# A change to a kernel

A Trainium2 kernel in raw Bass. Each change is traced through the code before it is run; then its result is given, and at the end why.

## The inputs

From the reference program:

~~~python
kernel_name = 'mk_prb_d1_jaxref_r8_286d53'
~~~

The reference program's inputs, by name, type and shape:

~~~text
L0_attn_hidden_states: float32 [2, 1024, 256]
L0_attn_Wq: float32 [256, 2048]
L0_attn_Wk: float32 [256, 512]
L0_attn_Wv: float32 [256, 512]
L0_attn_Wo: float32 [2048, 256]
L0_ffn_Wg: float32 [256, 8]
L0_ffn_w1: float32 [8, 256, 1024]
L0_ffn_w2: float32 [8, 1024, 256]
~~~

## The kernel

This version passes the check below. Parts that the changes do not touch are left out, as marked.

~~~python
import numpy as np
import concourse.bass as bass
from concourse import mybir
from contextlib import ExitStack
F32 = mybir.dt.float32
BF16 = mybir.dt.bfloat16
I32 = mybir.dt.int32
ALU = mybir.AluOpType
ACT = mybir.ActivationFunctionType
AX = mybir.AxisListType
P = 128
B, N, HID = 2, 1024, 256
H, KV, D = 16, 4, 128
GROUPS = H // KV
HD = GROUPS * D
KC = HID // P
CH = N // P
TILES = B * CH
TOK = B * N
QKV = HD + 2 * D
FF, E, TOP_K = 1024, 8, 2
FC = FF // P
CAP = -(-5 * TOK * TOP_K // (4 * E))
ST = CAP // P
SLOTS = E * CAP
HALF = CAP // 2
EPS = 1e-5
GATE_NORM = 16.0
# ... lines 29 to 34 stand in the diff
C_SIN = C_COS + CH * (D // 2)
C_NSIN = C_SIN + CH * (D // 2)
C_RANK = C_NSIN + CH * (D // 2)
C_BASE = C_RANK + E
C_ALL = C_BASE + E
def constants():
    j, i = np.arange(P)[:, None], np.arange(P)[None, :]
    c = np.zeros((P, C_ALL), np.float32)
    c[:, C_ID:C_ID + P] = j == i
    c[:, C_CUM:C_CUM + P] = (j <= i) / GATE_NORM
    c[:, C_STRICT:C_STRICT + P] = j < i
    c[:, C_ONES:C_ONES + P] = 1.0
    c[:, C_MIN:C_MIN + P] = np.where(j <= i, 3e38, 0.0)
    inv = (1.0 / np.float32(10000.0) ** (np.arange(0, D, 2, dtype=np.float32) / np.float32(D))).astype(np.float32)
    angle = (np.arange(N, dtype=np.float32)[:, None] * inv[None, :]).reshape(CH, P, D // 2).transpose(1, 0, 2)
    c[:, C_COS:C_SIN] = np.cos(angle).reshape(P, -1)
    c[:, C_SIN:C_NSIN] = np.sin(angle).reshape(P, -1)
    c[:, C_NSIN:C_RANK] = -np.sin(angle).reshape(P, -1)
    c[:, C_RANK:C_BASE] = E - np.arange(E)
    c[:, C_BASE:C_ALL] = CAP * np.arange(E)
    m = np.zeros((P, 2 * P), np.float32)
    m[:, 0:P] = j == i
    m[:, P:] = np.where(i <= j, 0.0, -BIG)
    return c, m
class Chain:
    def __init__(self, eng, sem, base):
        self.eng, self.sem, self.base, self.n = eng, sem, base, 0
    def __call__(self, ins):
        self.n += 1
        ins.then_inc(self.sem, 1)
        self.eng.wait_ge(self.sem, self.base + self.n)
def build(nc, x, wq, wkv, wo, wg, w1, w2, const, constb, out):
    ctx = ExitStack()
    with ctx:
# ... lines 69 to 80 left out
        wg_sb = sb("wg_sb", [P, KC, E])
# ... lines 82 to 93 left out
        psS = ctx.enter_context(nc.psum_tensor("psS", [P, 2, 1024], F32))
        psR = ctx.enter_context(nc.psum_tensor("psR", [P, 2, 512], F32))
# ... lines 96 to 99 left out
        rank = cst[:, C_RANK:C_RANK + E].unsqueeze(1).broadcast_to([P, TILES, E])
        ebase = cst[:, C_BASE:C_BASE + E].unsqueeze(1).broadcast_to([P, TILES, E])
# ... lines 102 to 111 left out
        small = [take(TILES * E).rearrange("p (t e) -> p t e", t=TILES) for _ in range(12)]
        tot_a = take(2 * TILES * E).rearrange("p (t e) -> p t e", e=E)
        tot_b = take(2 * TILES * E).rearrange("p (t e) -> p t e", e=E)
# ... lines 115 to 132 left out
        with nc.Block() as block:
# ... lines 134 to 173 left out
            def _(pe):
# ... lines 175 to 186 left out
                for t in range(TILES):
                    for k in range(KC):
                        last = pe.matmul(psM[:, t * E:(t + 1) * E], xnT[:, k, t * P:(t + 1) * P], wg_sb[:, k, :],
# ... lines 190 to 193 left out
                pe.matmul(psM[:, 256:256 + TILES * E], cst[:, C_STRICT:C_STRICT + P], picked, start=True, stop=True)
                pe.matmul(psM[:, 384:384 + TILES * E], cst[:, C_ONES:C_ONES + P], picked, start=True, stop=True)\
                  .then_inc(s_pos, 1)
            @block.vector
            def _(dve):
                ch = Chain(dve, s_a, 0)
# ... lines 200 to 214 left out
                ch(dve.tensor_copy(lg, psM[:, 0:TILES * E].rearrange("p (t e) -> p t e", e=E)))
                ch(dve.tensor_reduce(m1, lg, AX.X, ALU.max))
                dve.tensor_tensor(dl, lg, wide(m1, E), ALU.subtract).then_inc(s_dl, 1)
                ch(dve.tensor_tensor(eq, lg, wide(m1, E), ALU.is_equal))
                ch(dve.tensor_tensor(tmp, eq, rank, ALU.mult))
                ch(dve.tensor_reduce(t1, tmp, AX.X, ALU.max))
                ch(dve.tensor_tensor(oh1, tmp, wide(t1, E), ALU.is_equal))
                ch(dve.scalar_tensor_tensor(out=lg2, in0=oh1, scalar=-BIG, in1=lg, op0=ALU.mult, op1=ALU.add))
                ch(dve.tensor_reduce(m2, lg2, AX.X, ALU.max))
                ch(dve.tensor_tensor(eq, lg2, wide(m2, E), ALU.is_equal))
                ch(dve.tensor_tensor(tmp, eq, rank, ALU.mult))
                ch(dve.tensor_reduce(t2, tmp, AX.X, ALU.max))
                ch(dve.tensor_tensor(oh2, tmp, wide(t2, E), ALU.is_equal))
# ... lines 228 to 236 left out
                ch(dve.tensor_copy(tot_a[:, TILES:, :], psM[:, 384:512].rearrange("p (t e) -> p t e", e=E)))
# ... lines 238 to 242 left out
                ch(dve.tensor_tensor(slot, psM[:, 256:384].rearrange("p (t e) -> p t e", e=E),
# ... lines 244 to 262 left out
        w2_sb = take(2 * FC * HID).rearrange("p (s f d) -> p s f d", s=2, f=FC)
        xd = take(2 * ST * HID).rearrange("p (s t d) -> p s t d", s=2, t=ST)
        xdT = take(KC * CAP).rearrange("p (k n) -> p k n", k=KC)
        hT = take(FC * CAP).rearrange("p (f n) -> p f n", f=FC)
# ... lines 267 to 269 left out
        s_xd = [sem(f"s_xd_{s}") for s in range(2)]
        s_xt = sem("s_xt")
        s_xdT = sem("s_xdT")
        s_h = sem("s_h")
        s_hT = sem("s_hT")
        s_y = sem("s_y")
        s_yd = sem("s_yd")
        s_ys = sem("s_ys")
        XT = 3
        YT = 3
        XD_DEPS = 1
        xd_v = xdisp.rearrange("(e t p) d -> e p t d", e=E, p=P)
        yd_v = ydisp.rearrange("(e t p) d -> e p t d", e=E, p=P)
        with nc.Block() as block:
            @block.sync
            def _(sp):
                for s in range(2):
                    sp.dma_start(xd[:, s, :, :], xd_v[s]).then_inc(s_xd[s], 16)
                    sp.dma_start(w1_sb[:, s, :, :], w1[s]).then_inc(s_w1[s], 16)
                    sp.dma_start(w2_sb[:, s, :, :], w2[s]).then_inc(s_w2[s], 16)
                with sp.Fori(1, E // 2) as i:
                    for s in range(2):
                        e = 2 * i + s
                        sp.wait_ge(s_y, (e - 1) * YT)
                        sp.dma_start(xd[:, s, :, :], xd_v[bass.ds(e, 1)]).then_inc(s_xd[s], 16)
                        sp.dma_start(w1_sb[:, s, :, :], w1[bass.ds(e, 1)]).then_inc(s_w1[s], 16)
                        sp.dma_start(w2_sb[:, s, :, :], w2[bass.ds(e, 1)]).then_inc(s_w2[s], 16)
            @block.tensor
            def _(pe):
                with pe.Fori(0, E // 2) as i:
                    for s in range(2):
# ... lines 301 to 316 stand in the diff
                                                     w1_sb[:, s, k, f * P:(f + 1) * P],
# ... lines 318 to 327 stand in the diff
                                    last = pe.matmul(bank[:, (t % 2) * HID:(t % 2 + 1) * HID],
                                                     hT[:, f, t * P:(t + 1) * P], w2_sb[:, s, f, :],
                                                     start=f == 0, stop=f == FC - 1)
# ... lines 331 to 336 stand in the diff
                        for j in range(XT):
                            nt = min(2, ST - 2 * j)
                            dve.wait_ge(s_xt, e * XT + j + 1)
                            dve.tensor_copy(
                                xdT[:, :, 2 * j * P:(2 * j + nt) * P].rearrange("p k (t n) -> p t k n", n=P),
                                psR[:, j % 2, 0:nt * KC * P].rearrange("p (t k n) -> p t k n", k=KC, n=P))\
                               .then_inc(s_xdT, 1)
                        for f in range(FC):
                            dve.wait_ge(s_h, e * FC + f + 1)
                            dve.tensor_scalar(hT[:, f, :].rearrange("p (n c) -> p n c", n=2),
                                              psS[:, f % 2, :].rearrange("p (n c) -> p n c", n=2)[:, :, 0:HALF],
# ... lines 348 to 366 stand in the diff
        qk_exp = take((GROUPS + 1) * D).rearrange("p (h d) -> p h d", d=D)
        qk_soft = take((GROUPS + 1) * D).rearrange("p (h d) -> p h d", d=D)
        rope_a = take((GROUPS + 1) * D).rearrange("p (h d) -> p h d", d=D)
        rope_b = take((GROUPS + 1) * D).rearrange("p (h d) -> p h d", d=D)
        qk_rot = take((GROUPS + 1) * D).rearrange("p (h d) -> p h d", d=D)
        nmx = take(8)
        den = take(8)
        rden = take(8)
        kabs = take(D)
        kex = take(D)
        kln = take(D)
        klog = take(D)
        dec_p = take(P)
        dec_n = take(P)
        edge = take(2 * 8).rearrange("p (s k) -> p s k", s=2)
        qT = take(2 * HD).rearrange("p (s n) -> p s n", s=2)
        kT = take(N)
        v_sb = take(CH * D).rearrange("p (c d) -> p c d", d=D)
        qdT = take(2 * HD).rearrange("p (s n) -> p s n", s=2)
        kdT = take(P)
        kd = take(P)
        am = take(2 * HD).rearrange("p (s n) -> p s n", s=2)
        state = take(2 * D).rearrange("p (s n) -> p s n", s=2)
        state_sum = take(D)
        state_raw = take(D)
        prob = take(2 * N).rearrange("p (s n) -> p s n", s=2)
        hmx = take(GROUPS * 2)
        hden = take(GROUPS * 2)
        hrec = take(GROUPS * 2)
        pT = take(CH * HD).rearrange("p (c h q) -> p c h q", c=CH, h=GROUPS)
        oT = take(HD)
# ... lines 398 to 403 left out
        xst_ready = sem("xst_ready")
        qproj = sem("qproj")
        kvproj = sem("kvproj")
        kmax_ready = sem("kmax_ready")
        qmax_ready = sem("qmax_ready")
        raw_ready_qk = sem("raw_ready_qk")
        v_ready = sem("v_ready")
        kln_ready = sem("kln_ready")
        kden_ready = sem("kden_ready")
        qden_ready = sem("qden_ready")
        klog_ready = sem("klog_ready")
        rden_ready = sem("rden_ready")
        soft_ready = sem("soft_ready")
        rot_ready = sem("rot_ready")
        rfill = sem("rfill")
        dec_ready = sem("dec_ready")
        qT_ready = sem("qT_ready")
        kT_ready = sem("kT_ready")
        qdT_ready = sem("qdT_ready")
        kdT_ready = sem("kdT_ready")
        kd_ready = sem("kd_ready")
        am_ready = sem("am_ready")
        raw_ready = sem("raw_ready")
        state_ready = sem("state_ready")
        scored = sem("scored")
        hmax_ready = sem("hmax_ready")
        exped = sem("exped")
        hrec_ready = sem("hrec_ready")
        scaled = sem("scaled")
        pT_act = sem("pT_act")
        pT_dve = sem("pT_dve")
        pv_done = sem("pv_done")
        oT_ready = sem("oT_ready")
        acc_done = sem("acc_done")
        act_own = sem("act_own")
        pool_own = sem("pool_own")
        dve_own = sem("dve_own")
        turns = []
        def list_prep(p):
            turns.extend((what, p) for what in ("cum", "qrot", "krot", "qsoft", "ksoft"))
        def list_linear(p):
            turns.append(("att", p))
            if p < CH - 1:
                turns.append(("kd", p))
        list_prep(0)
        list_linear(0)
        turns.append(("outer", 0))
        for c in range(CH):
            if c:
                turns.append(("out", c - 1))
            for h in range(GROUPS):
                if c >= 4:
                    turns.append(("pa", c * GROUPS + h - 4 * GROUPS))
                turns.append(("pd", c * GROUPS + h))
                if h == 0 and c + 1 < CH:
                    list_prep(c + 1)
                if h == 1 and c + 1 < CH:
                    list_linear(c + 1)
            if c + 1 < CH - 1:
                turns.append(("outer", c + 1))
        turns.append(("out", CH - 1))
        RT = len(turns)
        assert RT % 2 == 0
        READ_BY = {"cum": (dec_ready, CH), "qrot": (qT_ready, CH), "krot": (kT_ready, CH), "qsoft": (qdT_ready, CH),
                   "ksoft": (kdT_ready, CH), "att": (am_ready, CH), "kd": (kd_ready, CH - 1),
                   "outer": (raw_ready, CH - 1), "pa": (pT_act, 4 * GROUPS), "pd": (pT_dve, CH * GROUPS),
                   "out": (acc_done, CH)}
# ... lines 471 to 515 stand in the diff
                        last.then_inc(rfill, 1)
                        r = begin("ksoft", p)
# ... lines 518 to 540 stand in the diff
                            k1 = min(k0 + 512, keys - P)
                            pe.matmul(psS[:, h % 2, k0:k1], q, kT[:, k0:k1], start=True, stop=True)
                        own = psS[:, h % 2, keys - P:keys]
                        pe.matmul(own, q, kT[:, keys - P:keys], start=True, stop=False)
                        last = pe.matmul(own, identb, causalb, start=False, stop=True)
# ... lines 546 to 552 stand in the diff
                            for kb in range(4):
                                last = pe.transpose(r[:, kb * P:(kb + 1) * P], prob[:, h % 2, kb * P:(kb + 1) * P], ident)
                            last.then_inc(rfill, 1)
                            k0 = 4
                        r = begin("pd", n)
                        for kb in range(k0, c + 1):
                            last = pe.transpose(r[:, (kb - k0) * P:(kb - k0 + 1) * P],
                                                prob[:, h % 2, kb * P:(kb + 1) * P], ident)
                        last.then_inc(rfill, 1)
# ... lines 562 to 582 stand in the diff
                                             wo_sb[:, bass.ds(kv, 1), h, :],
                                             start=h == 0, stop=h == GROUPS - 1)
                        last.then_inc(rfill, 1)
                    project(0)
                    turn_over(0)
                    linear(0)
                    outer(0)
                    for c in range(CH):
                        if c + 1 < CH:
                            project(c + 1)
                        score(c, 0)
                        score(c, 1)
                        if c:
                            outputs(c - 1)
                        turn_probs(c, 0)
                        score(c, 2)
                        if c + 1 < CH:
                            turn_over(c + 1)
                        turn_probs(c, 1)
                        score(c, 3)
                        if c + 1 < CH:
                            linear(c + 1)
                        turn_probs(c, 2)
                        turn_probs(c, 3)
                        if c + 1 < CH - 1:
                            outer(c + 1)
                        values(c)
# ... lines 610 to 635 stand in the diff
                            last = act.activation(qk_exp[:, h, :], psM[:, h * D:(h + 1) * D], ACT.Exp,
                                                  bias=nmx[:, h:h + 1], accum_out=den[:, h:h + 1])
                        last.then_inc(qden_ready, 1)
                    def decays(p):
# ... lines 640 to 669 stand in the diff
                    def columns(c, h):
# ... lines 671 to 684 stand in the diff
                    decays(0)
                    rotated(0)
                    turned_keys(0)
                    for c in range(CH):
                        more = c + 1 < CH
                        if more:
                            read_kv(c + 1)
                        exps(c, 0)
                        if more:
                            read_q(c + 1)
                        exps(c, 1)
                        columns(c, 0)
                        exps(c, 2)
                        if more:
                            decays(c + 1)
                            rotated(c + 1)
                        columns(c, 1)
                        exps(c, 3)
                        if more:
                            turned_keys(c + 1)
                        columns(c, 2)
                        columns(c, 3)
                        read_out(c)
                    assert own.n == 3 * CH
# ... lines 709 to 752 stand in the diff
                        filled(dve, g, "ksoft", p)
                        dve.tensor_tensor(kdT, bank("ksoft", p)[:, 0:P], dec_n, ALU.mult).then_inc(kdT_ready, 1)
                    def masked(p):
                        filled(dve, g, "att", p)
                        dve.tensor_tensor(am[:, p % 2, :].rearrange("p (h t) -> p h t", t=P),
                                          bank("att", p).rearrange("p (h t) -> p h t", t=P), causal_min,
                                          ALU.min).then_inc(am_ready, 1)
                    def add_state(p):
                        if p == CH - 1:
                            return
                        filled(dve, g, "outer", p)
                        m = bank("outer", p)[:, 0:D]
                        if p:
                            own(dve.tensor_tensor(state_sum, m, state[:, p % 2, :], ALU.add))
# ... lines 767 to 796 stand in the diff
                    key_max(0)
                    query_max(0)
                    log_decay(0)
                    soft_sums(0)
                    decayed(0)
                    masked(0)
                    add_state(0)
                    for c in range(CH):
                        more = c + 1 < CH
                        if more:
                            key_max(c + 1)
                        head_max(c, 0)
                        if more:
                            query_max(c + 1)
                        head_max(c, 1)
                        if more:
                            log_decay(c + 1)
                        head_sum(c, 0)
                        if more:
                            soft_sums(c + 1)
                        if c:
                            add_out(c - 1)
                        head_sum(c, 1)
                        columns(c, 0)
                        head_max(c, 2)
                        if more:
                            start_state(c + 1)
                            decayed(c + 1)
                        head_sum(c, 2)
                        columns(c, 1)
                        head_max(c, 3)
                        if more:
                            masked(c + 1)
                        head_sum(c, 3)
                        columns(c, 2)
                        columns(c, 3)
                        if more:
                            add_state(c + 1)
                    add_out(CH - 1)
                    assert own.n == CH - 2
            @block.gpsimd
            def _(pool):
                for k in range(TOP_K):
                    for t in range(TILES):
                        pool.indirect_dma_start(
                            out=rows[k][:, t, :], out_offset=None, in_=ydisp,
# ... lines 843 to 861 stand in the diff
                        pool.tensor_tensor(rope_b[:, :, 0:half], qk_sb[:, :, half:D], table(nsin, GROUPS + 1), ALU.mult)
                        own(pool.tensor_tensor(rope_b[:, :, half:D], qk_sb[:, :, 0:half], table(sin, GROUPS + 1), ALU.mult))
# ... lines 864 to 878 stand in the diff
                    stage(0)
                    stage(1)
                    rotate(0)
                    soften(0)
                    for p in range(1, CH):
                        rotate(p)
                        stage(p + 1)
                        soften(p)
                    assert own.n == CH
        s_sum = sem("s_sum")
        s_out = sem("s_out")
        with nc.Block() as block:
            @block.vector
            def _(dve):
                dve.wait_ge(s_gat, 16 * TOP_K * TILES)
                for t in range(TILES):
                    for k in range(TOP_K):
                        if k:
                            dve.wait_ge(s_sum, 2 * t + 1)
                        dve.scalar_tensor_tensor(out=acc[:, t, :], in0=rows[k][:, t, :], scalar=gate[:, k, t:t + 1],
                                                 in1=acc[:, t, :], op0=ALU.mult, op1=ALU.add).then_inc(s_sum, 1)
            @block.sync
            def _(sp):
                for t in range(0, TILES, 4):
                    sp.wait_ge(s_sum, 2 * (t + 4))
                    sp.dma_start(out[t * P:(t + 4) * P, :].rearrange("(t p) d -> p t d", p=P), acc[:, t:t + 4, :])\
                      .then_inc(s_out, 16)
                sp.wait_ge(s_out, 16 * (TILES // 4))
def kernel(L0_attn_hidden_states, L0_attn_Wq, L0_attn_Wk, L0_attn_Wv, L0_attn_Wo, L0_ffn_Wg, L0_ffn_w1, L0_ffn_w2):
    import concourse.bacc as bacc
# ... lines 909 to 934 left out
~~~

## The check

Each version is built for the chip and then run in the instruction-level simulator with its race detector on. The run must end, and the outputs must be finite and agree with the reference within bounds. A version can fail by a data race, a semaphore race, a deadlock, NaN or inf, wrong values, a read of memory that it has not written, or a refusal by the build. The simulator fills memory that was never written with NaN and refuses most reads of bytes that still belong to an earlier tile.

## Change 1, to the kernel above

~~~diff
--- before.py
+++ after.py
@@ -29,6 +29,8 @@
 SCALE = float(D) ** -0.5
 BIG = 1e30
 MID = D // 2 - 1
+START = 1
+EXP_AND_LN = 6
 FAR = 8192.0
 C_ID, C_CUM, C_STRICT, C_ONES, C_MIN = (P * i for i in range(5))
 C_COS = 5 * P
@@ -301,16 +303,16 @@
                         e = 2 * i + s
                         pe.wait_ge(s_xd[s], 16 * i + 16)
                         for j in range(XT):
-                            pe.wait_ge(s_xdT, e * XT + max(j - 1, 0))
+                            pe.wait_ge(s_xdT, START + e * XT + max(j - 1, 0))
                             for t in range(2 * j, min(2 * j + 2, ST)):
                                 for k in range(KC):
                                     last = pe.transpose(psR[:, j % 2, ((t % 2) * KC + k) * P:((t % 2) * KC + k + 1) * P],
                                                         xd[:, s, t, k * P:(k + 1) * P], ident)
                             last.then_inc(s_xt, 1)
-                        pe.wait_ge(s_xdT, (e + 1) * XT)
+                        pe.wait_ge(s_xdT, START + (e + 1) * XT)
                         pe.wait_ge(s_w1[s], 16 * i + 16)
                         for f in range(FC):
-                            pe.wait_ge(s_hT, e * FC + max(f - 1, 0))
+                            pe.wait_ge(s_hT, START + e * FC + max(f - 1, 0))
                             for n in range(2):
                                 for k in range(KC):
                                     last = pe.matmul(psS[:, f % 2, n * 512:n * 512 + HALF],
@@ -318,10 +320,10 @@
                                                      xdT[:, k, n * HALF:(n + 1) * HALF],
                                                      start=k == 0, stop=k == KC - 1)
                             last.then_inc(s_h, 1)
-                        pe.wait_ge(s_hT, (e + 1) * FC)
+                        pe.wait_ge(s_hT, START + (e + 1) * FC)
                         pe.wait_ge(s_w2[s], 16 * i + 16)
                         for j in range(YT):
-                            pe.wait_ge(s_yd, e * YT + max(j - 1, 0))
+                            pe.wait_ge(s_yd, START + e * YT + max(j - 1, 0))
                             bank = (psM, psO)[j % 2]
                             for t in range(2 * j, min(2 * j + 2, ST)):
                                 for f in range(FC):
@@ -331,6 +333,8 @@
                             last.then_inc(s_y, 1)
             @block.vector
             def _(dve):
+                dve.sem_inc(s_xdT, START)
+                dve.sem_inc(s_hT, START)
                 with dve.Fori(0, E // 2) as i:
                     for s in range(2):
                         e = 2 * i + s
@@ -348,19 +352,21 @@
                                               0.0, None, ALU.max).then_inc(s_hT, 1)
             @block.scalar
             def _(act):
+                act.sem_inc(s_yd, START)
+                act.sem_inc(s_ys, START)
                 with act.Fori(0, E // 2) as i:
                     for s in range(2):
                         e = 2 * i + s
-                        act.wait_ge(s_ys, 16 * e)
+                        act.wait_ge(s_ys, START + 16 * e)
                         for j in range(YT):
                             nt = min(2, ST - 2 * j)
                             act.wait_ge(s_y, e * YT + j + 1)
                             act.activation(yd[:, 2 * j:2 * j + nt, :],
                                            (psM, psO)[j % 2][:, 0:nt * HID].rearrange("p (t d) -> p t d", t=nt),
                                            ACT.Copy).then_inc(s_yd, 1)
-                        act.wait_ge(s_yd, (e + 1) * YT)
+                        act.wait_ge(s_yd, START + (e + 1) * YT)
                         act.dma_start(yd_v[bass.ds(e, 1)], yd).then_inc(s_ys, 16)
-                act.wait_ge(s_ys, 16 * E)
+                act.wait_ge(s_ys, START + 16 * E)
         at[0] = 0
         xst = take(2 * KC * P).rearrange("p (s k t) -> p s k t", s=2, k=KC)
         qk_sb = take((GROUPS + 1) * D).rearrange("p (h d) -> p h d", d=D)
@@ -471,45 +477,47 @@
         def bank(*key):
             return psR[:, turns.index(key) % 2, :]
         def filled(eng, g, *key):
-            eng.wait_ge(rfill, g * RT + turns.index(key) + 1)
+            eng.wait_ge(rfill, START + g * RT + turns.index(key) + 1)
         with nc.Block() as block:
             @block.tensor
             def _(pe):
                 pe.wait_ge(s_wqkv, 32)
                 pe.wait_ge(s_wo, 16)
+                for counted in (qproj, kvproj, rfill, scored, pv_done):
+                    pe.sem_inc(counted, START)
                 with pe.Fori(0, B) as b, pe.Fori(0, KV) as kv:
                     g = b * KV + kv
                     def begin(*key):
                         n = turns.index(key)
                         what, i = turns[n - 2]
                         read, times = READ_BY[what]
-                        pe.wait_ge(read, g * times + (i + 1 if n >= 2 else 0))
+                        pe.wait_ge(read, START + g * times + (i + 1 if n >= 2 else 0))
                         return bank(*key)
                     def project(p):
-                        pe.wait_ge(xst_ready, g * CH + p + 1)
-                        pe.wait_ge(qden_ready, g * CH + p)
+                        pe.wait_ge(xst_ready, START + g * CH + p + 1)
+                        pe.wait_ge(qden_ready, START + g * CH + p)
                         for k in range(KC):
                             last = pe.matmul(psM[:, :], xst[:, p % 2, k, :], wq_sb[:, bass.ds(kv, 1), k, :],
                                              start=k == 0, stop=k == KC - 1)
                         last.then_inc(qproj, 1)
-                        pe.wait_ge(oT_ready, g * CH + max(p - 1, 0))
+                        pe.wait_ge(oT_ready, START + g * CH + max(p - 1, 0))
                         for k in range(KC):
                             last = pe.matmul(psO[:, 0:2 * D], xst[:, p % 2, k, :], wkv_sb[:, bass.ds(kv, 1), k, :],
                                              start=k == 0, stop=k == KC - 1)
                         last.then_inc(kvproj, 1)
                     def turn_over(p):
                         u = g * CH + p
-                        pe.wait_ge(klog_ready, u + 1)
+                        pe.wait_ge(klog_ready, START + u + 1)
                         r = begin("cum", p)
                         pe.matmul(r[:, 0:P], klog, cum, start=True, stop=True).then_inc(rfill, 1)
-                        pe.wait_ge(rot_ready, u + 1)
+                        pe.wait_ge(rot_ready, START + u + 1)
                         r = begin("qrot", p)
                         for h in range(GROUPS):
                             last = pe.transpose(r[:, h * P:(h + 1) * P], qk_rot[:, h, :], ident)
                         last.then_inc(rfill, 1)
                         r = begin("krot", p)
                         pe.transpose(r[:, 0:P], qk_rot[:, GROUPS, :], ident).then_inc(rfill, 1)
-                        pe.wait_ge(soft_ready, u + 1)
+                        pe.wait_ge(soft_ready, START + u + 1)
                         r = begin("qsoft", p)
                         for h in range(GROUPS):
                             last = pe.transpose(r[:, h * P:(h + 1) * P], qk_soft[:, h, :], ident)
@@ -518,23 +526,23 @@
                         pe.transpose(r[:, 0:P], qk_soft[:, GROUPS, :], ident).then_inc(rfill, 1)
                     def linear(p):
                         u = g * CH + p
-                        pe.wait_ge(kdT_ready, u + 1)
-                        pe.wait_ge(qdT_ready, u + 1)
+                        pe.wait_ge(kdT_ready, START + u + 1)
+                        pe.wait_ge(qdT_ready, START + u + 1)
                         r = begin("att", p)
                         pe.matmul(r, kdT, qdT[:, p % 2, :], start=True, stop=True).then_inc(rfill, 1)
                         if p < CH - 1:
                             r = begin("kd", p)
                             pe.transpose(r[:, 0:P], kdT, ident).then_inc(rfill, 1)
                     def outer(p):
-                        pe.wait_ge(kd_ready, g * (CH - 1) + p + 1)
-                        pe.wait_ge(v_ready, g * CH + p + 1)
+                        pe.wait_ge(kd_ready, START + g * (CH - 1) + p + 1)
+                        pe.wait_ge(v_ready, START + g * CH + p + 1)
                         r = begin("outer", p)
                         pe.matmul(r[:, 0:D], kd, v_sb[:, p, :], start=True, stop=True).then_inc(rfill, 1)
                     def score(c, h):
                         if h == 0:
-                            pe.wait_ge(qT_ready, g * CH + c + 1)
-                            pe.wait_ge(kT_ready, g * CH + c + 1)
-                        pe.wait_ge(exped, g * CH * GROUPS + max(c * GROUPS + h - 1, 0))
+                            pe.wait_ge(qT_ready, START + g * CH + c + 1)
+                            pe.wait_ge(kT_ready, START + g * CH + c + 1)
+                        pe.wait_ge(exped, START + g * CH * GROUPS + max(c * GROUPS + h - 1, 0))
                         keys = (c + 1) * P
                         q = qT[:, c % 2, h * P:(h + 1) * P]
                         for k0 in range(0, keys - P, 512):
@@ -546,7 +554,7 @@
                         last.then_inc(scored, 1)
                     def turn_probs(c, h):
                         n = c * GROUPS + h
-                        pe.wait_ge(scaled, g * CH * GROUPS + n + 1)
+                        pe.wait_ge(scaled, START + g * CH * GROUPS + n + 1)
                         k0 = 0
                         if c >= 4:
                             r = begin("pa", n - 4 * GROUPS)
@@ -562,21 +570,21 @@
                     def values(c):
                         u = g * CH + c
                         if c + 1 < CH:
-                            pe.wait_ge(kden_ready, u + 2)
+                            pe.wait_ge(kden_ready, START + u + 2)
                         else:
-                            pe.wait_ge(oT_ready, u)
+                            pe.wait_ge(oT_ready, START + u)
                         if c:
-                            pe.wait_ge(state_ready, g * (CH - 1) + c)
+                            pe.wait_ge(state_ready, START + g * (CH - 1) + c)
                             pe.matmul(psO[:, :], state[:, c % 2, :], qdT[:, c % 2, :], start=True, stop=False)
                         if c >= 4:
-                            pe.wait_ge(pT_act, g * 4 * GROUPS + (c - 3) * GROUPS)
-                        pe.wait_ge(pT_dve, (u + 1) * GROUPS)
+                            pe.wait_ge(pT_act, START + g * 4 * GROUPS + (c - 3) * GROUPS)
+                        pe.wait_ge(pT_dve, START + (u + 1) * GROUPS)
                         for kb in range(c + 1):
                             last = pe.matmul(psO[:, :], v_sb[:, kb, :], pT[:, kb, :, :].rearrange("p h q -> p (h q)"),
                                              start=c == 0, stop=kb == c)
                         last.then_inc(pv_done, 1)
                     def outputs(c):
-                        pe.wait_ge(oT_ready, g * CH + c + 1)
+                        pe.wait_ge(oT_ready, START + g * CH + c + 1)
                         r = begin("out", c)
                         for h in range(GROUPS):
                             last = pe.matmul(r[:, 0:HID], oT[:, h * P:(h + 1) * P],
@@ -610,26 +618,32 @@
                     outputs(CH - 1)
             @block.scalar
             def _(act):
+                for counted in (raw_ready_qk, v_ready, kln_ready, kden_ready, qden_ready, dec_ready, qT_ready, kT_ready,
+                                kd_ready, exped, pT_act, oT_ready, act_own):
+                    act.sem_inc(counted, START)
+                act.add_instruction(mybir.InstLoadActFuncSet(name=nc.get_next_instruction_name(),
+                                                             engine=mybir.EngineType.Activation,
+                                                             act_func_set_id=EXP_AND_LN))
                 with act.Fori(0, B) as b, act.Fori(0, KV) as kv:
                     g = b * KV + kv
-                    own = Chain(act, act_own, g * 3 * CH)
+                    own = Chain(act, act_own, START + g * 3 * CH)
                     def read_kv(p):
                         u = g * CH + p
-                        act.wait_ge(kmax_ready, u + 1)
-                        act.wait_ge(pv_done, g * CH)
+                        act.wait_ge(kmax_ready, START + u + 1)
+                        act.wait_ge(pv_done, START + g * CH)
                         act.activation(v_sb[:, p, :], psO[:, D:2 * D], ACT.Copy).then_inc(v_ready, 1)
-                        act.wait_ge(rot_ready, u)
-                        act.wait_ge(klog_ready, u)
+                        act.wait_ge(rot_ready, START + u)
+                        act.wait_ge(klog_ready, START + u)
                         act.activation(qk_sb[:, GROUPS, :], psO[:, 0:D], ACT.Copy).then_inc(raw_ready_qk, 1)
                         own(act.activation(kabs, psO[:, 0:D], ACT.Abs))
                         own(act.activation(kex, kabs, ACT.Exp, scale=-1.0))
                         act.activation(kln, kex, ACT.Ln, bias=1.0).then_inc(kln_ready, 1)
-                        act.wait_ge(soft_ready, u)
+                        act.wait_ge(soft_ready, START + u)
                         act.activation(qk_exp[:, GROUPS, :], psO[:, 0:D], ACT.Exp, bias=nmx[:, GROUPS:GROUPS + 1],
                                        accum_out=den[:, GROUPS:GROUPS + 1]).then_inc(kden_ready, 1)
                     def read_q(p):
                         u = g * CH + p
-                        act.wait_ge(qmax_ready, u + 1)
+                        act.wait_ge(qmax_ready, START + u + 1)
                         act.activation(qk_sb[:, 0:GROUPS, :].rearrange("p h d -> p (h d)"), psM[:, :], ACT.Copy,
                                        scale=SCALE).then_inc(raw_ready_qk, 1)
                         for h in range(GROUPS):
@@ -640,30 +654,30 @@
                         u = g * CH + p
                         filled(act, g, "cum", p)
                         G, e = bank("cum", p), edge[:, p % 2, :]
-                        act.wait_ge(raw_ready, g * (CH - 1) + max(p - 1, 0))
-                        act.wait_ge(state_ready, g * (CH - 1))
+                        act.wait_ge(raw_ready, START + g * (CH - 1) + max(p - 1, 0))
+                        act.wait_ge(state_ready, START + g * (CH - 1))
                         act.activation(e[:, 0:1], G[:, MID:MID + 1], ACT.Copy)
                         own(act.activation(e[:, 1:2], G[:, MID:MID + 1], ACT.Copy, scale=-1.0))
                         act.activation(e[:, 2:3], G[:, MID:MID + 1], ACT.Exp)
                         act.activation(e[:, 3:4], G[:, P - 1:P], ACT.Exp, bias=e[:, 1:2])
-                        act.wait_ge(qdT_ready, u)
-                        act.wait_ge(kdT_ready, u)
+                        act.wait_ge(qdT_ready, START + u)
+                        act.wait_ge(kdT_ready, START + u)
                         act.activation(dec_n, G[:, 0:P], ACT.Exp, scale=-1.0, bias=e[:, 0:1])
                         act.activation(dec_p, G[:, 0:P], ACT.Exp, bias=e[:, 1:2]).then_inc(dec_ready, 1)
                     def rotated(p):
                         filled(act, g, "qrot", p)
-                        act.wait_ge(scored, GROUPS * (g * CH + max(p - 1, 0)))
+                        act.wait_ge(scored, START + GROUPS * (g * CH + max(p - 1, 0)))
                         act.activation(qT[:, p % 2, :], bank("qrot", p), ACT.Copy).then_inc(qT_ready, 1)
                         filled(act, g, "krot", p)
                         act.activation(kT[:, p * P:(p + 1) * P], bank("krot", p)[:, 0:P], ACT.Copy).then_inc(kT_ready, 1)
                     def exps(c, h):
                         n = c * GROUPS + h
                         keys = (c + 1) * P
-                        act.wait_ge(hmax_ready, g * CH * GROUPS + n + 1)
+                        act.wait_ge(hmax_ready, START + g * CH * GROUPS + n + 1)
                         if n >= 2:
                             filled(act, g, "pd", n - 2)
                         else:
-                            act.wait_ge(rfill, g * RT)
+                            act.wait_ge(rfill, START + g * RT)
                         i = (c % 2) * GROUPS + h
                         act.activation(prob[:, h % 2, 0:keys], psS[:, h % 2, 0:keys], ACT.Exp, bias=hmx[:, i:i + 1],
                                        accum_out=hden[:, i:i + 1]).then_inc(exped, 1)
@@ -671,14 +685,14 @@
                         if c >= 4:
                             n = (c - 4) * GROUPS + h
                             filled(act, g, "pa", n)
-                            act.wait_ge(pv_done, g * CH + c)
+                            act.wait_ge(pv_done, START + g * CH + c)
                             act.activation(pT[:, 0:4, h, :], bank("pa", n).rearrange("p (k q) -> p k q", k=4), ACT.Copy)                               .then_inc(pT_act, 1)
                     def turned_keys(p):
                         if p < CH - 1:
                             filled(act, g, "kd", p)
                             act.activation(kd, bank("kd", p)[:, 0:P], ACT.Copy).then_inc(kd_ready, 1)
                     def read_out(c):
-                        act.wait_ge(pv_done, g * CH + c + 1)
+                        act.wait_ge(pv_done, START + g * CH + c + 1)
                         act.activation(oT, psO[:, :], ACT.Copy).then_inc(oT_ready, 1)
                     read_kv(0)
                     read_q(0)
@@ -709,44 +723,47 @@
             @block.vector
             def _(dve):
                 causal_min = cst[:, C_MIN:C_MIN + P].unsqueeze(1).broadcast_to([P, GROUPS, P])
+                for counted in (kmax_ready, qmax_ready, klog_ready, rden_ready, qdT_ready, kdT_ready, am_ready,
+                                raw_ready, state_ready, hmax_ready, hrec_ready, scaled, pT_dve, acc_done, dve_own):
+                    dve.sem_inc(counted, START)
                 with dve.Fori(0, B) as b, dve.Fori(0, KV) as kv:
                     g = b * KV + kv
-                    own = Chain(dve, dve_own, g * (CH - 2))
+                    own = Chain(dve, dve_own, START + g * (CH - 2))
                     def key_max(p):
-                        dve.wait_ge(kvproj, g * CH + p + 1)
-                        dve.wait_ge(kden_ready, g * CH + p)
+                        dve.wait_ge(kvproj, START + g * CH + p + 1)
+                        dve.wait_ge(kden_ready, START + g * CH + p)
                         dve.tensor_reduce(nmx[:, GROUPS:GROUPS + 1], psO[:, 0:D], AX.X, ALU.max, negate=True)\
                            .then_inc(kmax_ready, 1)
                     def query_max(p):
-                        dve.wait_ge(qproj, g * CH + p + 1)
-                        dve.wait_ge(qden_ready, g * CH + p)
+                        dve.wait_ge(qproj, START + g * CH + p + 1)
+                        dve.wait_ge(qden_ready, START + g * CH + p)
                         dve.tensor_reduce(nmx[:, 0:GROUPS], psM[:, :].rearrange("p (h d) -> p h d", d=D), AX.X, ALU.max,
                                           negate=True).then_inc(qmax_ready, 1)
                     def log_decay(p):
-                        dve.wait_ge(kln_ready, g * CH + p + 1)
+                        dve.wait_ge(kln_ready, START + g * CH + p + 1)
                         if p:
                             filled(dve, g, "cum", p - 1)
                         else:
-                            dve.wait_ge(rfill, g * RT)
+                            dve.wait_ge(rfill, START + g * RT)
                         dve.scalar_tensor_tensor(out=klog, in0=qk_sb[:, GROUPS, :], scalar=0.0, in1=kln, op0=ALU.min,
                                                  op1=ALU.subtract).then_inc(klog_ready, 1)
                     def soft_sums(p):
-                        dve.wait_ge(kden_ready, g * CH + p + 1)
-                        dve.wait_ge(qden_ready, g * CH + p + 1)
-                        dve.wait_ge(soft_ready, g * CH + p)
+                        dve.wait_ge(kden_ready, START + g * CH + p + 1)
+                        dve.wait_ge(qden_ready, START + g * CH + p + 1)
+                        dve.wait_ge(soft_ready, START + g * CH + p)
                         dve.reciprocal(rden[:, 0:GROUPS + 1], den[:, 0:GROUPS + 1]).then_inc(rden_ready, 1)
                     def start_state(p):
                         if p:
-                            dve.wait_ge(dec_ready, g * CH + p + 1)
-                            dve.wait_ge(raw_ready, g * (CH - 1) + p)
-                            dve.wait_ge(pv_done, g * CH + p - 1)
+                            dve.wait_ge(dec_ready, START + g * CH + p + 1)
+                            dve.wait_ge(raw_ready, START + g * (CH - 1) + p)
+                            dve.wait_ge(pv_done, START + g * CH + p - 1)
                             dve.tensor_scalar(state[:, p % 2, :], state_raw, edge[:, p % 2, 2:3], None, ALU.mult)\
                                .then_inc(state_ready, 1)
                     def decayed(p):
                         u = g * CH + p
-                        dve.wait_ge(dec_ready, u + 1)
+                        dve.wait_ge(dec_ready, START + u + 1)
                         filled(dve, g, "qsoft", p)
-                        dve.wait_ge(pv_done, g * CH + max(p - 1, 0))
+                        dve.wait_ge(pv_done, START + g * CH + max(p - 1, 0))
                         dve.tensor_tensor(qdT[:, p % 2, :].rearrange("p (h t) -> p h t", t=P),
                                           bank("qsoft", p).rearrange("p (h t) -> p h t", t=P),
                                           dec_p.unsqueeze(1).broadcast_to([P, GROUPS, P]), ALU.mult).then_inc(qdT_ready, 1)
@@ -767,30 +784,30 @@
                             m = state_sum
                         dve.tensor_scalar(state_raw, m, edge[:, p % 2, 3:4], None, ALU.mult).then_inc(raw_ready, 1)
                     def head_max(c, h):
-                        dve.wait_ge(scored, (g * CH + c) * GROUPS + h + 1)
+                        dve.wait_ge(scored, START + (g * CH + c) * GROUPS + h + 1)
                         i = (c % 2) * GROUPS + h
                         dve.tensor_reduce(hmx[:, i:i + 1], psS[:, h % 2, 0:(c + 1) * P], AX.X, ALU.max, negate=True)\
                            .then_inc(hmax_ready, 1)
                     def head_sum(c, h):
-                        dve.wait_ge(exped, (g * CH + c) * GROUPS + h + 1)
+                        dve.wait_ge(exped, START + (g * CH + c) * GROUPS + h + 1)
                         i = (c % 2) * GROUPS + h
                         dve.reciprocal(hrec[:, i:i + 1], hden[:, i:i + 1]).then_inc(hrec_ready, 1)
-                        dve.wait_ge(hrec_ready, (g * CH + c) * GROUPS + h + 1)
+                        dve.wait_ge(hrec_ready, START + (g * CH + c) * GROUPS + h + 1)
                         pr = prob[:, h % 2, 0:(c + 1) * P]
                         dve.tensor_scalar(pr, pr, hrec[:, i:i + 1], None, ALU.mult).then_inc(scaled, 1)
                     def columns(c, h):
                         n = c * GROUPS + h
                         filled(dve, g, "pd", n)
-                        dve.wait_ge(pv_done, g * CH + c)
+                        dve.wait_ge(pv_done, START + g * CH + c)
                         r, k0 = bank("pd", n), 4 if c >= 4 else 0
                         if c > k0:
                             dve.tensor_copy(pT[:, k0:c, h, :], r[:, 0:(c - k0) * P].rearrange("p (k q) -> p k q", q=P))
-                        dve.wait_ge(am_ready, g * CH + c + 1)
+                        dve.wait_ge(am_ready, START + g * CH + c + 1)
                         dve.tensor_tensor(pT[:, c, h, :], r[:, (c - k0) * P:(c - k0 + 1) * P],
                                           am[:, c % 2, h * P:(h + 1) * P], ALU.add).then_inc(pT_dve, 1)
                     def add_out(c):
                         filled(dve, g, "out", c)
-                        dve.wait_ge(acc_done, g * CH)
+                        dve.wait_ge(acc_done, START + g * CH)
                         rows_c = acc[:, bass.ds(b * CH + c, 1), :].rearrange("p t d -> p (t d)")
                         dve.scalar_tensor_tensor(out=rows_c, in0=bank("out", c)[:, 0:HID], scalar=0.5, in1=rows_c,
                                                  op0=ALU.mult, op1=ALU.add).then_inc(acc_done, 1)
@@ -843,19 +860,21 @@
                             in_offset=bass.IndirectOffsetOnAxis(ap=slot_out[:, k, t:t + 1], axis=0))\
                             .then_inc(s_gat, 16)
                 half = D // 2
+                for counted in (xst_ready, soft_ready, rot_ready, pool_own):
+                    pool.sem_inc(counted, START)
                 with pool.Fori(0, B) as b, pool.Fori(0, KV) as kv:
                     g = b * KV + kv
-                    own = Chain(pool, pool_own, g * CH)
+                    own = Chain(pool, pool_own, START + g * CH)
                     def stage(p):
                         if p < CH:
-                            pool.wait_ge(kvproj, g * CH + max(p - 1, 0))
+                            pool.wait_ge(kvproj, START + g * CH + max(p - 1, 0))
                             pool.tensor_copy(xst[:, p % 2, :, :], xnT[:, :, bass.ds(b * N + p * P, P)])\
                                 .then_inc(xst_ready, 1)
                     def rotate(p):
                         u = g * CH + p
                         def table(t, n):
                             return t[:, p, :].unsqueeze(1).broadcast_to([P, n, half])
-                        pool.wait_ge(raw_ready_qk, 2 * u + 2)
+                        pool.wait_ge(raw_ready_qk, START + 2 * u + 2)
                         pool.tensor_tensor(rope_a.rearrange("p h (i d) -> p (h i) d", i=2),
                                            qk_sb.rearrange("p h (i d) -> p (h i) d", i=2),
                                            table(cos, 2 * (GROUPS + 1)), ALU.mult)
@@ -864,15 +883,15 @@
                         if p:
                             filled(pool, g, "krot", p - 1)
                         else:
-                            pool.wait_ge(rfill, g * RT)
+                            pool.wait_ge(rfill, START + g * RT)
                         pool.tensor_tensor(qk_rot, rope_a, rope_b, ALU.add).then_inc(rot_ready, 1)
                     def soften(p):
                         u = g * CH + p
-                        pool.wait_ge(rden_ready, u + 1)
+                        pool.wait_ge(rden_ready, START + u + 1)
                         if p:
                             filled(pool, g, "ksoft", p - 1)
                         else:
-                            pool.wait_ge(rfill, g * RT)
+                            pool.wait_ge(rfill, START + g * RT)
                         pool.tensor_tensor(qk_soft, qk_exp,
                                            rden[:, 0:GROUPS + 1].unsqueeze(2).broadcast_to([P, GROUPS + 1, D]),
                                            ALU.mult).then_inc(soft_ready, 1)
~~~

### Trace

1. The hunks, in order.
- Constants: adds `START = 1` and `EXP_AND_LN = 6`.
- Expert block, tensor: adds `START` to waits on `s_xdT`, `s_hT`, `s_yd`.
- Expert block, vector: adds `sem_inc` of `s_xdT` and `s_hT`.
- Expert block, scalar: adds `sem_inc` of `s_yd` and `s_ys`; shifts waits on both.
- Attention `filled` and tensor: shifts `rfill`, the `READ_BY` waits and every loop wait; adds `sem_inc` of five semaphores.
- Attention scalar: `sem_inc` of thirteen, an added `InstLoadActFuncSet`, a shifted `Chain` base, shifted waits.
- Attention vector: `sem_inc` of fifteen, shifted base and waits.
- Attention gpsimd: `sem_inc` of four, shifted base and waits.
No buffer, bank, shape or data index moves.

2. Expert block, `s_xdT`. Vector runs `dve.sem_inc(s_xdT, START)` once, outside the loop. Its copies then raise it by 1, XT = 3 per expert. Trip e=0: tensor waits 1, 1, 2 for j=0, 1, 2, then `START + (e + 1) * XT` = 4. The value after the third copy is 1+3 = 4. Trip e=4: waits 13, 13, 14, then 16; after five experts the value is 16. Last, e=7: 22, 22, 23, then 25 = 1+24. Each threshold corresponds to the same copy as before.

3. `s_hT`: FC = 8. At e=0 the waits are 1, 1, 2, ..., 7, then 9. The value is 1 after the `sem_inc` and 9 after eight `tensor_scalar` increments. At e=7 the final wait is 65 = 1+64. `s_xt` and `s_h` get no `sem_inc`, and `dve.wait_ge(s_xt, e * XT + j + 1)` and `dve.wait_ge(s_h, e * FC + f + 1)` remain unshifted, which agrees. `s_y` likewise: `sp.wait_ge(s_y, (e - 1) * YT)` and `act.wait_ge(s_y, e * YT + j + 1)` are both bare.

4. `s_yd` and `s_ys`. YT = 3. Tensor waits 1, 1, 2 on `s_yd` at e=0, and scalar waits `START + (e + 1) * YT` = 4 before its DMA. For `s_ys`, e=0 waits for 1, met by scalar's own `sem_inc`; e=1 waits for 17 = 1+16; the exit waits `START + 16 * E` = 129. Since each store is waited for before the next output copy, only one is in flight.
Question: is a DMA semaphore starting at 1 a fault? The Trainium skill's DMA page asks for a dedicated semaphore, 0 at first DMA use, with waits at multiples of 16. This change departs from that wording. By the same page's arithmetic, the full 16 increments mean that all the data landed. With a base of exactly 1, threshold 17 needs all sixteen: 1+15 = 16 does not pass. The `sem_inc` precedes the first `act.dma_start` on the same program, with a wait for 1 between them. Ordering therefore holds. Whether a builder check rejects the mixture is not shown, and this remains a residual risk.

5. Is any new increment racing with a wait? Every `sem_inc` is issued by the engine that also does all later increments of that semaphore, before its loop. A wait for 1 on another engine can be met only by that `sem_inc`, because the owner cannot dispatch its producing instruction first. Higher values need the producing instructions. No second engine increments any of them, except the DMA completion of step 4.

6. Ownership in the attention block. Tensor produces `qproj`, `kvproj`, `rfill`, `scored`, `pv_done`: all in its list. Scalar produces `raw_ready_qk`, `v_ready`, `kln_ready`, `kden_ready`, `qden_ready`, `dec_ready`, `qT_ready`, `kT_ready`, `kd_ready`, `exped`, `pT_act`, `oT_ready`, and uses `act_own`: thirteen, all listed. Vector produces the fourteen from `kmax_ready` to `acc_done`, plus `dve_own`: all listed. Gpsimd produces `xst_ready`, `rot_ready`, `soft_ready`, with `pool_own`: all listed. No semaphore with a shifted wait is left out or incremented twice.

7. Is any wait left unshifted? Going through the tensor bodies: `begin`, `project`, `turn_over`, `linear`, `outer`, `score`, `turn_probs`, `values`, `outputs` all carry `START`. Scalar: `read_kv`, `read_q`, `decays`, `rotated`, `exps`, `columns`, `read_out` carry it, and `turned_keys` waits only through `filled`. Vector: `masked` and `add_state` wait only through `filled` and `own`; the others are shifted, the inner `hrec_ready` wait included. Gpsimd: `stage`, `rotate`, `soften` are shifted, and both `rfill, START + g * RT` branches too. An unshifted one would have passed one increment early; none is found.

8. `rfill` numbers. RT counts 40 preparation turns, 8 att, 7 kd, 7 outer, 16 pa, 32 pd and 8 out: 118, which is even. At g=0, `filled` for ("cum", 0) waits 1+0+0+1 = 2, the value after `sem_inc` and the first fill. At g=1 it waits 120 = 1+118+1. At g=7 the last turn waits 1+826+118 = 945, which is 1+8·118.

9. `begin` at n=0 picks `turns[-2]` = ("pd", 31) and waits `pT_dve` ≥ 1+g·32; at n=1 it picks ("out", 7) with `acc_done` ≥ 1+g·8. At g=0 both are met by vector's `sem_inc`. At g=1 they need 33 and 9, all of the previous group. In the middle, n=2 at g=3 reads ("cum", 0): `dec_ready` ≥ 1+24+1 = 26, the first `dec_ready` increment of that group.

10. `Chain` bases. Scalar does 3 own steps per chunk, 24 per group; base 1+24g, first wait 2 at g=0, met by 1+1. Vector: base 1+6g with six increments (p = 1 to 6). Gpsimd: base 1+8g with eight. The asserts compare `own.n`, which does not include the base, and so still hold.

11. Does the startup now form a cycle? Tensor first waits `s_wqkv` 32 and `s_wo` 16, then increments. Gpsimd issues its gathers, increments, then `stage(0)` waits `kvproj` ≥ 1, which tensor gives without needing gpsimd. Tensor's `project(0)` needs `xst_ready` ≥ 2, `qden_ready` ≥ 1 and `oT_ready` ≥ 1; scalar increments the latter two before any wait of its own. Vector increments before waiting. No engine waits ahead of its increments on something in this list. The weight loads are issued in left-out lines; no printed part of this block issues them, so the new `kvproj` wait does not block them from here. No cycle.

12. The added table load. It stands before scalar's loop, whose functions are Copy, Abs, Exp and Ln. The Trainium skill's ScalarE page says one named set holds both exp and ln, with cheap functions in every set. The number 6 for that set is not confirmed by it. The page also says the compiler back end puts a load before each activation needing one, so a different set would cost an extra load instead of wrong data. The instruction has no tensor operand and adds no access. Whether the constructor accepts exactly these arguments cannot be settled from the printed code.

13. Weighing. All arithmetic shifts match one increment by the producing engine, so no data order changes. The riskiest new use is `s_ys`, closed by `act.wait_ge(s_ys, START + 16 * e)`, whose 17 cannot be met by fewer than sixteen completions. The remaining doubt is a build refusal over that semaphore or the table load. A pass is the forecast.

Verdict before the run: it passes the check (chance of passing: 80 in 100).

### Result

The version passed the check.

## Why change 1 passed

A near version failed with a data race:

~~~text
PsumBankConflict: PSUM bank conflict (core 0): PE WRITE(psR) and the earlier Activation READ(psR) both use PSUM bank 4, partitions 0-31, and nothing orders them: the earlier instruction is Activation instruction #56 and engine PE is only synchronized with Activation instructions through #48.
Prior Instruction I-2088 : ACT Activation out=[dt.float32@arena_set+5145:[[21900, 128], [1, 1]]] in=[dt.float32@psR_set+63:[[1024, 128], [1, 1]], 0, -1, 0] func=ActivationFunctionType.Copy  update:S[act_own]++1
[cut]
~~~

From that version to this one:

~~~diff
--- before.py
+++ after.py
@@ -478,5 +478,5 @@
             return psR[:, turns.index(key) % 2, :]
         def filled(eng, g, *key):
-            eng.wait_ge(rfill, g * RT + turns.index(key) + 1)
+            eng.wait_ge(rfill, START + g * RT + turns.index(key) + 1)
         with nc.Block() as block:
             @block.tensor
~~~

The easiest break was `filled`, the helper behind nearly every wait for a psR fill. Tensor raises `rfill` by 1 before its loop, so `eng.wait_ge(rfill, START + g * RT + turns.index(key) + 1)` asks 2 for ("cum", 0) at g=0: the `sem_inc` plus the cum matmul's own increment.

Without `START` the threshold is 1, which `pe.sem_inc` meets alone. Scalar's `decays(0)` may then read `G[:, MID:MID + 1]` before the matmul writes it.

The near run shows this. The named read is a Copy from psR+63, which is MID, updating `act_own`: `own(act.activation(e[:, 1:2], ...))`. PE was synchronized only through Activation #48. Counting back from #56: two edge copies, four query exps, the query copy and the key exp put `kln` at #48, and tensor knows `kln` through `klog_ready`. So the PE write, whose instruction is not shown, is likely the cum matmul of chunk 0 in bank 4.

The deciding rule is from code and message: a wait threshold must include the semaphore's starting value. The PSUM page adds that different engines on one bank and quadrant need ordering. The near version on a chip: not run.

The trace in hindsight. Steps 7 and 8 decided it: step 7 states that an unshifted wait "would have passed one increment early", and step 8 counts ("cum", 0) at 2. The near failure is that case. Recounted: RT is 40+8+7+7+16+32+8 = 118, and the last fill is 1+826+118 = 945.

Step 13 ranked `s_ys` as the riskiest use; the near run shows a fault at `rfill`, which step 8 had closed. The pass settles the doubts of steps 4 and 12 about a refusal by the build or checker; it does not settle which table set number 6 selects on a chip. Step 11 noted that the weight loads are issued in left-out lines.

To carry over. When a semaphore's starting value is raised, check that every wait on it adds the same offset, shared helpers such as `filled` first: one missed offset lets the wait pass an increment early.
